# Perceiver block: long-context cross-attention, latent attention and gated mixture of experts

A Trainium2 kernel in raw Bass, and a series of changes to it. Each change is traced through the code, then its result is given.

The kernel splits weights, queries and 4,416 context columns, taken in nine chunks, into high and low parts: the scalar queue copies the high part, and `pool` or `dve` subtracts it to leave the low part. The tensor queue projects keys and values, then four head pairs of 35 key tiles each go through scores, a subtracted maximum, an exponential in an eight-slot ring and sums in PSUM. While one pair is attended, the keys and maxima (`look`) of the next are prepared. The attention result is projected and added to the residual, and a second attention and nine gated feed-forward passes follow. Every engine has its own queue, and only semaphore counts order one engine against another and guard the eight PSUM banks.

## The inputs

The reference program's inputs, by name, type and shape:

~~~text
x: float32 [1, 256, 256]
ctx_768: float32 [1, 4096, 192]
L0_xattn_prompt: float32 [1, 64, 256]
L0_xattn_w_prompt: float32 [256, 192]
L0_xattn_w_img: float32 [256, 192]
L0_xattn_w_q: float32 [256, 512]
L0_xattn_w_k: float32 [192, 512]
L0_xattn_w_v: float32 [192, 512]
L0_xattn_w_out: float32 [512, 256]
L0_xattn_b_out: float32 [256]
L0_attn_Wq_down: float32 [256, 1024]
L0_attn_Wk_down: float32 [256, 1024]
L0_attn_Wv_down: float32 [256, 1024]
L0_attn_Wq_up_c: float32 [64, 8]
L0_attn_Wq_up_e: float32 [64, 8]
L0_attn_Wk_up_c: float32 [64, 8]
L0_attn_Wk_up_e: float32 [64, 8]
L0_attn_Wv_up: float32 [64, 16]
L0_attn_Wc: float32 [256, 256]
L0_ffn_gate_w: float32 [256, 8]
L0_ffn_base_wgu: float32 [256, 1408]
L0_ffn_base_wd: float32 [704, 256]
L0_ffn_exp_wgu: float32 [8, 256, 1408]
L0_ffn_exp_wd: float32 [8, 704, 256]
~~~

## The kernel

This version passes the check below. Parts that the changes do not touch are left out, as marked.

~~~python
import math
from contextlib import ExitStack
import numpy as np
import concourse.bass as bass
from concourse import mybir
F32 = mybir.dt.float32
F32R = mybir.dt.float32r
ALU = mybir.AluOpType
ACT = mybir.ActivationFunctionType
AX_X = mybir.AxisListType.X
P = 128
T, C = 256, 256
TT, CC = T // P, C // P
D_CTX = 192
REST = D_CTX - P
N_CTX, N_PROMPT = 4096, 64
KEYS = N_CTX + N_PROMPT + T
JT = (KEYS + P - 1) // P
CHUNK = 512
NCH = (KEYS + CHUNK - 1) // CHUNK
XH, XD = 8, 64
PAIRS = XH // 2
AH, AL, AD = 16, 64, 16
AG = AH // 4
WPAD = C + 16
E, I = 8, 704
IFULL, ITAIL = I // P, I % P
ICH = IFULL + 1
EPS = 1e-5
NEG = -1e30
def keys_of(c):
    return min(CHUNK, KEYS - c * CHUNK)
def tiles_of(c):
    return range(4 * c, min(4 * c + 4, JT))
def rows_of(jt):
    return min(P, KEYS - jt * P)
def place(p, c):
    return p * NCH + (c if p == 0 else (c + 1) % NCH)
RAW = ((0, 1), (1, 2), (2, 4), (4, 6), (6, 8))
KEYS_AT = {0: NCH - 1} | {4 * c + 3: c for c in range(NCH - 1)}
LOOKS_AT = {}
# ... lines 42 to 45 left out
LAG = 3
VG = [(_jt, min(_jt + 2, JT)) for _jt in range(0, JT, 2)]
def values_at(n):
    g, odd = divmod(n - JT - LAG - 2, 2)
    return g if not odd and 0 <= g < len(VG) else None
def rope_tables():
# ... lines 52 to 57 left out
    for r in range(4):
# ... lines 59 to 61 left out
        tab[swapped, :T] = sin.T * np.tile(np.float32([-1, 1]), half // 2)[:, None]
# ... lines 63 to 66 left out
def perceiver(nc, x, ctxT, promptT, w_prompt, w_img, w_q, w_k, w_v, w_out, b_out, wdT, ups, w_c,
              gate_w, base_wgu, base_wd, exp_wgu, exp_wd, rope, out):
    with ExitStack() as stack:
        sem_of = {}
        def sem(name):
            sem_of[name] = stack.enter_context(nc.semaphore(name))
            return sem_of[name]
        top = [0]
        def at(name, shape, dt, offset=None):
            size = int(np.prod(shape[1:])) * 4
            if offset is None:
                offset = base + top[0]
                top[0] += (size + 31) // 32 * 32
            return nc.alloc_sbuf_tensor_at(name, shape, dt, offset=offset)
        def psum(name):
            return stack.enter_context(nc.psum_tensor(name, [P, 512], F32))
# ... lines 83 to 89 left out
        c1l = at("c1l", [P, KEYS], F32R)
        cr = at("cr", [P, KEYS], F32R)
        ks8 = at("ks8", [P, 2, 2, KEYS - N_CTX], F32R)
        qs_at = base + top[0]
# ... lines 94 to 101 left out
        ident = at("ident", [P, P], F32)
        mask = at("mask", [P, 2 * P], F32)
        ones = at("ones", [P, P], F32)
        onesr = at("onesr", [P, P], F32R)
        gsel = at("gsel", [P, XD], F32)
        RING = 8
        ering_at = base + top[0]
        ering = at("ering", [P, RING, 512], F32)
        mb_at = base + top[0]
        mb = at("mb", [P, 2, 512], F32)
        xn = at("xn", [P, TT, C], F32, mb_at)
        xnT = at("xnT", [P, CC, T], F32, mb_at + TT * C * 4)
        den = at("den", [P, 512], F32)
        pvs = at("pvs", [P, T], F32)
        rden = at("rden", [P, T], F32)
        diag_at = base + top[0]
        diag = at("diag", [P, 512], F32R)
        ot_at = base + top[0]
        ot = at("ot", [P, PAIRS, T], F32)
        xs = at("xs", [P, TT, C], F32)
        bb = at("bb", [P, C], F32)
        mx = at("mx", [P, 4, NCH], F32)
        m4 = at("m4", [P, 2, 4], F32)
        st = at("st", [P, TT, 6], F32)
        ag = at("ag", [P, TT, 2], F32)
# ... lines 127 to 139 left out
        def staged(name, shape):
            stage[0] += int(np.prod(shape[1:])) * 4
            assert stage[0] <= v_at
            return at(name, shape, F32, stage[0] - int(np.prod(shape[1:])) * 4)
# ... lines 144 to 154 left out
        SLOT = (CC * 2 * I + ICH * C) * 4
# ... lines 156 to 176 left out
        NSLOT = 4
# ... lines 178 to 181 left out
        def expert_buffer(name, shape, dt=F32R):
            ffn[0] += int(np.prod(shape[1:])) * 4
            assert ffn[0] <= ident_at
            return at(name, shape, dt, ffn[0] - int(np.prod(shape[1:])) * 4)
# ... lines 186 to 212 left out
        cw = at("cw", [P, TT, 8], F32, cw_at + 544)
        bank = [psum(f"bank{i}") for i in range(8)]
        ST, PJ, PR, PV, DEN = bank[0:3], bank[3], bank[4:6], bank[6], bank[7]
        XT = PR
# ... lines 217 to 220 left out
        wc_in, wc_zero = sem("wc_in"), sem("wc_zero")
        wout_in = sem("wout_in")
        out_done, tab_in, gsel_ready = sem("out_done"), sem("tab_in"), sem("gsel_ready")
        const_ready, bd_zero, bd_ready = sem("const_ready"), sem("bd_zero"), sem("bd_ready")
        fold_done, fold_out = sem("fold_done"), sem("fold_out")
        ln_ready, sd_ready, xn_ready, xt_done, xt_ready = (
            sem("ln_ready"), sem("sd_ready"), sem("xn_ready"), sem("xt_done"), sem("xt_ready"))
        dchain = sem("dchain")
        qp_done, qh_ready, ql_ready = sem("qp_done"), sem("qh_ready"), sem("ql_ready")
        xc_done = sem("xc_done")
        whi, wlo = sem("whi"), sem("wlo")
        chi, c1lo, c1lo8, crlo = sem("chi"), sem("c1lo"), sem("c1lo8"), sem("crlo")
        crlo_v = sem("crlo_v")
        vp_done, vp_out = sem("vp_done"), sem("vp_out")
        kp_done, khi, klo = sem("kp_done"), sem("khi"), sem("klo")
        pr_done, pr_max = sem("pr_done"), sem("pr_max")
        dg_ready, mb_done, mb_ready = sem("dg_ready"), sem("mb_done"), sem("mb_ready")
        st_done, mid_ready, e_ready, pv_done = sem("st_done"), sem("mid_ready"), sem("e_ready"), sem("pv_done")
        rden_ready = sem("rden_ready")
        dsp_ready = sem("dsp_ready")
        quad_done = sem("quad_done")
        den_out, pv_out, db_done, ot_ready = sem("den_out"), sem("pv_out"), sem("db_done"), sem("ot_ready")
        xo_done, xb_ready = sem("xo_done"), sem("xb_ready")
        kb_done, k2_ready = sem("kb_done"), sem("k2_ready")
        qk_done, qk_ready, v2_done, v2_ready = sem("qk_done"), sem("qk_ready"), sem("v2_done"), sem("v2_ready")
# ... lines 246 to 257 left out
        def takes(what, release, count):
            st_at[what] = len(st_free)
            st_free.append((release, count))
# ... lines 261 to 271 left out
        def st_bank(*what):
            return ST[st_at[what] % 3]
        def key_cols(p, h, rows, lo, hi):
            if lo >= N_CTX:
                return ks8[rows, p % 2, h, lo - N_CTX:hi - N_CTX]
            return ks[rows, h, lo:hi]
        QP = (PV, DEN)
        def of_head(q, i, h):
            return q[:, 4 * i:4 * i + 4, :].rearrange("p (a two) t -> p a two t", two=2)[:, :, h, :]
        def quads(n):
            return n // JT * ((JT + 3) // 4) + n % JT // 4 + 1
        ALL = slice(0, P)
        LOOK_ORDER = [(c, k) for j in sorted(LOOKS_AT) for c, k in LOOKS_AT[j]]
        def looked(p, c, k):
            return 4 * NCH * p + (4 * c + k if p == 0 else LOOK_ORDER.index((c, k)))
        def expert(e):
            return (base_wgu, base_wd) if e == 0 else (exp_wgu[e - 1], exp_wd[e - 1])
        def GU(n):
            return bank[n % 6]
        def Y(e, tt):
            return bank[6 + (e + (tt if e == E else 0)) % 2][:, tt * C:(tt + 1) * C]
        def gate_up_pieces(e, main, tail):
            raw = wgu[e % NSLOT]
            return ((raw[:, :, 0:2 * P], main[e % 2][:, :, 0:2 * P]),
                    (raw[:, :, 2 * P:IFULL * P], main[e % 2][:, :, 2 * P:IFULL * P]),
                    (raw[:, :, IFULL * P:I], tail[e % 2][:, :, :]))
        def pt_dst(i):
            return pt[:, :, :].rearrange("p h k -> p (h k)")[:, 512 * i:512 * i + 512]
        @block.sync
        def _(sp):
            sp.dma_start(xs[:, :, :], x.rearrange("(t p) c -> p t c", p=P)).then_inc(x_in, 16)
            sp.dma_start(wq[:, :, :], w_q.rearrange("(a p) n -> p a n", p=P)).then_inc(qw_in, 16)
            def context_in(i):
                a, b = RAW[i]
                for part in range(2):
                    rows = P if part == 0 else REST
                    sp.dma_start(raw[0:rows, a:b, part, :],
                                 ctxT[part * P:part * P + rows, a * CHUNK:b * CHUNK].rearrange(
                                     "p (c k) -> p c k", k=CHUNK)).then_inc(raw_in[i], 16)
            def key_value_weights(i, w, arrived):
                sp.dma_start(wraw[:, 2 * i, :], w[0:P, :]).then_inc(arrived, 16)
                for half in range(2):
                    sp.dma_start(wraw[64 * half:64 * half + REST, 2 * i + 1, :], w[P:D_CTX, :]).then_inc(arrived, 16)
            key_value_weights(0, w_k, kw_in)
            context_in(0)
# ... lines 317 to 336 left out
            sp.wait_ge(vp_out, 2 * len(VG))
            sp.dma_start(wout[:, :, :], w_out.rearrange("(a p) c -> p a c", p=P)).then_inc(wout_in, 16)
            for e in range(E + 1):
                s = e % NSLOT
                if e == 0:
                    sp.wait_ge(pv_done, PAIRS * JT)
                    sp.dma_start(tab[:, :], rope).then_inc(tab_in, 16)
                if e >= NSLOT:
# ... lines 345 to 357 left out
        def _(pool):
            pool.memset(ident[:], 0.0).then_inc(const_ready, 1)
            pool.memset(mask[:], 0.0).then_inc(const_ready, 1)
            pool.memset(ones[:], 1.0).then_inc(const_ready, 1)
            pool.memset(epst[:], EPS).then_inc(const_ready, 1)
            for e in range(E):
                pool.memset(iota8[:, e:e + 1], float(e)).then_inc(const_ready, 1)
            pool.wait_ge(const_ready, 4 + E)
            pool.affine_select(out=ident[:, :], in_=ident[:, :], compare_op=ALU.not_equal, fill=1.0, base=0,
                               pattern=[[-1, P]], channel_multiplier=1).then_inc(const_ready, 1)
            pool.affine_select(out=mask[:, P:2 * P], in_=mask[:, P:2 * P], compare_op=ALU.is_ge, fill=NEG, base=0,
                               pattern=[[-1, P]], channel_multiplier=1).then_inc(const_ready, 1)
            for c in range(NCH - 1):
                cols = slice(c * CHUNK, (c + 1) * CHUNK)
                pool.wait_ge(chi, 2 * c + 1)
                if c >= 2:
                    pool.wait_ge(crlo, c - 1)
                pool.tensor_tensor(c1l[:, cols], raw[:, c, 0, :], c1h[:, cols].bitcast(F32),
                                   ALU.subtract).then_inc(c1lo, 1)
                if c:
                    pool.wait_ge(chi, 2 * c + 2)
                    pool.wait_ge(c1lo, c + 1)
                    pool.tensor_tensor(cr[REST:P, cols], raw[0:REST, c, 1, :], cr[0:REST, cols].bitcast(F32),
                                       ALU.subtract).then_inc(crlo, 1)
            pool.wait_ge(pv_done, PAIRS * JT)
            pool.memset(v2[:, :, C:WPAD], 0.0).then_inc(wc_zero, 1)
            pool.memset(wc[:, :, :], 0.0).then_inc(wc_zero, 1)
            pool.wait_ge(quad_done, quads(PAIRS * JT - 1))
            for r in range(4):
                pool.memset(q2m[:, r, :, :], 0.0).then_inc(q2m_zero, 1)
            pool.wait_ge(wc_zero, 2)
            for r in range(4):
                pool.dma_start(wc[32 * r:32 * r + AD, :, :],
                               w_c.rearrange("(g r d) c -> r d g c", g=AG, r=4)[r]).then_inc(wc_in, 16)
            for e in range(E + 1):
                pool.wait_ge(wdh, e + 1)
                if e >= 2:
                    pool.wait_ge(yd_done, TT * (e - 1))
                pool.tensor_tensor(wd_l[e % 2][:, :, :], wd[e % NSLOT][:, :, :], wd_h[e % 2][:, :, :].bitcast(F32),
                                   ALU.subtract).then_inc(wdl, 1)
        CONST = 6 + E
        @block.scalar
        def _(act):
            def ln_root(n):
                for tt in range(TT):
                    act.wait_ge(ln_ready, TT * n + tt + 1)
                    act.activation(sd[:, tt:tt + 1], ag[:, tt, 1:2], ACT.Sqrt, bias=epst[:, 0:1]).then_inc(sd_ready, 1)
            def load_table(function):
                act.activation(spare[:, :], epst[:, :], function)
            def xt_copy(n, ct, xnT):
                act.wait_ge(xt_done, CC * n + ct + 1)
                act.activation(xnT[:, ct, :], XT[ct][:, 0:T], ACT.Copy).then_inc(xt_ready, 1)
# ... lines 410 to 413 left out
            def weights_hi(i):
                act.wait_ge((kw_in, vw_in)[i], 48)
                for k, w in enumerate(((wk1h, wkrh), (wv1h, wvrh))[i]):
                    act.activation(w[:, :], wraw[:, 2 * i + k, :], ACT.Copy).then_inc(whi, 1)
            def queries_hi(i):
                act.wait_ge(qp_done, i + 1)
                for h in range(2):
                    for half in range(2):
                        rows, to = slice(64 * h, 64 * h + 64), slice(64 * half, 64 * half + 64)
                        act.activation(of_head(qh, i, h)[to], QP[i][rows, :].rearrange("p (a t) -> p a t", a=2),
                                       ACT.Copy).then_inc(qh_ready, 1)
            def context_hi(c):
                cols = slice(c * CHUNK, c * CHUNK + keys_of(c))
                if c < NCH - 1:
                    act.wait_ge(raw_in[[a <= c < b for a, b in RAW].index(True)], 32)
                    first, rest = raw[:, c, 0, :], raw[0:REST, c, 1, :]
                else:
                    act.wait_ge(xc_done, 1)
                    first, rest = PV[:, 0:keys_of(c)], DEN[0:REST, 0:keys_of(c)]
                act.activation(c1h[:, cols], first, ACT.Copy).then_inc(chi, 1)
                act.activation(cr[0:REST, cols], rest, ACT.Copy).then_inc(chi, 1)
            weights_hi(0)
            context_hi(0)
            weights_hi(1)
            def values_out(half, g):
                a, b = VG[g]
                act.wait_ge(vp_done, half * len(VG) + g + 1)
                if half == 0:
                    c = min(a // 4, NCH - 2)
                    act.wait_ge(*((crlo, c) if c else (crlo_v, 1)))
                    act.wait_ge(c1lo, c + 1)
                ps = st_bank("values", half, g)
                r = rows_of(b - 1)
                act.activation(v[0:r, a:b, :], ps[0:r, 0:256 * (b - a)].rearrange("p (j d) -> p j d", d=4 * XD),
                               ACT.Copy).then_inc(vp_out, 1)
            def keys_hi(p, c, h):
                w = keys_of(c)
                rows = slice(64 * h, 64 * h + 64)
                act.wait_ge(kp_done, place(p, c) + 1)
                act.activation(key_cols(p, h, rows, c * CHUNK, c * CHUNK + w), PJ[rows, 0:w], ACT.Copy).then_inc(khi, 1)
            def mb_copy(p):
                act.wait_ge(mb_done, p + 1)
                if p >= 2:
                    act.wait_ge(mid_ready, JT * (p - 1))
                act.activation(mb[:, p % 2, :], PR[0][:, :], ACT.Copy).then_inc(mb_ready, 1)
            for c in range(NCH):
                if c + 1 < NCH:
                    context_hi(c + 1)
                if c == 2:
                    queries_hi(1)
                keys_hi(0, c, 0)
                keys_hi(0, c, 1)
                if c == 0:
                    queries_hi(0)
                for g in range(2 * c, min(2 * c + 2, len(VG))):
                    values_out(0, g)
            for i in range(5):
                w, half = divmod(i, 2)
                act.wait_ge(fold_done, i + 1)
                act.activation(wdt_s[:, w, 2 * half:2 * half + 2, :], st_bank("fold", i)[:, :].rearrange("p (g c) -> p g c", g=2),
                               ACT.Copy).then_inc(fold_out, 1)
            for i, dst in enumerate((weff["q"][:, 0, :], weff["q"][:, 1, :], weff["k"][:, 0, :], weff["k"][:, 1, :],
                                     weff["v"][:, :, :].rearrange("p a c -> p (a c)"))):
                act.wait_ge(fold_done, 5 + i + 1)
                act.activation(dst, st_bank("fold", 5 + i)[:, :], ACT.Copy).then_inc(fold_out, 1)
            mb_copy(0)
            def exp_tile(n):
                r = rows_of(n % JT)
                act.wait_ge(mid_ready, n + 1)
                e = ering[0:r, n % RING, :]
                act.activation(e, e, ACT.Exp, scale=XD ** -0.5).then_inc(e_ready, 1)
            def sums_out(p):
                act.wait_ge(pv_done, JT * (p + 1))
                if p:
                    act.wait_ge(ot_ready, p)
                act.activation(pvs[:, :], PV[:, 0:T], ACT.Copy).then_inc(pv_out, 1)
            for n in range(PAIRS * JT):
                p, j = divmod(n, JT)
                ahead = p + 1 < PAIRS
                if j == 0 and p:
                    mb_copy(p)
                if j == 0 and ahead:
                    keys_hi(p + 1, NCH - 1, 0)
                    keys_hi(p + 1, NCH - 1, 1)
                if ahead and j and j % 4 == 0:
                    keys_hi(p + 1, j // 4 - 1, 0)
                exp_tile(n)
# ... lines 501 to 510 left out
            def gate_up_hi(e, k):
# ... lines 512 to 515 left out
                raw, part = gate_up_pieces(e, gu_h, gt_h)[k]
                act.activation(part, raw, ACT.Copy).then_inc(guh, 1)
            load_table(ACT.Sqrt)
            act.wait_ge(pv_done, PAIRS * JT)
            for m, src in ((mask4[:, :, :], mask[:, P:2 * P].rearrange("p (a k) -> p a k", a=1).broadcast_to([P, 4, P])),
                           (mask2[:, :, :], mask[:, :].rearrange("p (a k) -> p a k", a=1).broadcast_to([P, 2, 2 * P])),
# ... lines 522 to 534 left out
            act.wait_ge(v2_done, 1)
            act.activation(v2[:, :, 0:C], bank[4][:, :].rearrange("p (t c) -> p t c", t=TT), ACT.Copy).then_inc(v2_ready, 1)
            for b in range(12):
                heads, w = heads_of(b)
# ... lines 539 to 545 left out
            for i in TP_BY_ACT:
                act.wait_ge(tp_done, i + 1)
                act.activation(pt_dst(i), bank[TP_BANK[i]][:, :], ACT.Copy).then_inc(tpa, 1)
            gate_up_hi(0, 0)
            gate_up_hi(0, 1)
# ... lines 551 to 583 left out
        def _(dve):
            chain = [0]
            def link(ins):
                chain[0] += 1
                ins.then_inc(dchain, 1)
                dve.wait_ge(dchain, chain[0])
            def layernorm(n, src, xn, added=None, added_done=None):
# ... lines 591 to 596 left out
                for tt in range(TT):
                    dve.wait_ge(sd_ready, TT * n + tt + 1)
                    link(dve.reciprocal(rs[:, tt:tt + 1], sd[:, tt:tt + 1]))
                    dve.tensor_scalar(xn[:, tt, :], src[:, tt, :], ag[:, tt, 0:1], rs[:, tt:tt + 1],
                                      ALU.subtract, ALU.mult).then_inc(xn_ready, 1)
            for bd in (bdq, bdk, bdv):
                dve.memset(bd[:], 0.0).then_inc(bd_zero, 1)
# ... lines 604 to 608 left out
            def weights_lo(i):
                for k, (w, h) in enumerate((((wk1l, wk1h), (wkrl, wkrh)), ((wv1l, wv1h), (wvrl, wvrh)))[i]):
                    dve.wait_ge(whi, 2 * i + k + 1)
                    dve.tensor_tensor(w[:, :], wraw[:, 2 * i + k, :], h[:, :].bitcast(F32), ALU.subtract).then_inc(wlo, 1)
            def queries_lo(i, k):
                h, half = divmod(k, 2)
                rows, to = slice(64 * h, 64 * h + 64), slice(64 * half, 64 * half + 64)
                dve.wait_ge(qh_ready, 4 * i + 4)
                dve.tensor_tensor(of_head(ql, i, h)[to], QP[i][rows, :].rearrange("p (a t) -> p a t", a=2),
                                  of_head(qh, i, h)[rows].bitcast(F32), ALU.subtract).then_inc(ql_ready, 1)
            def context_lo(c):
                w = keys_of(c)
                cols = slice(c * CHUNK, c * CHUNK + w)
                dve.wait_ge(chi, 2 * c + 2)
                rest = raw[0:REST, c, 1, :] if c < NCH - 1 else DEN[0:REST, 0:w]
                dve.tensor_tensor(cr[REST:P, cols], rest, cr[0:REST, cols].bitcast(F32), ALU.subtract).then_inc(crlo_v, 1)
                if c == NCH - 1:
                    dve.tensor_tensor(c1l[:, cols], PV[:, 0:w], c1h[:, cols].bitcast(F32), ALU.subtract).then_inc(c1lo8, 1)
            weights_lo(0)
            context_lo(0)
            weights_lo(1)
            def keys_lo(p, c, h):
                w = keys_of(c)
                rows, other = slice(64 * h, 64 * h + 64), slice(64 - 64 * h, 128 - 64 * h)
                lo, hi = c * CHUNK, c * CHUNK + w
                dve.wait_ge(khi, 2 * place(p, c) + h + 1)
                dve.tensor_tensor(key_cols(p, h, other, lo, hi), PJ[rows, 0:w],
                                  key_cols(p, h, rows, lo, hi).bitcast(F32), ALU.subtract).then_inc(klo, 1)
            def look_max(p, c, k):
                dve.wait_ge(pr_done, looked(p, c, k) + 1)
                dve.tensor_reduce(mx[:, k, c:c + 1], PR[k % 2][:, 0:keys_of(c)], AX_X, ALU.max).then_inc(pr_max, 1)
            def pair_max(p):
                dve.wait_ge(pr_max, 4 * NCH * (p + 1))
                link(dve.tensor_reduce(m4[:, p % 2, :], mx[:, :, :], AX_X, ALU.max))
                if p:
                    dve.wait_ge(mb_done, p)
                for k in range(4):
                    dve.tensor_scalar(diag[:, k * P:(k + 1) * P], ident[:, :], m4[:, p % 2, k:k + 1], None,
                                      ALU.mult).then_inc(dg_ready, 1)
            def up_projections():
                dve.wait_ge(const_ready, CONST)
                dve.wait_ge(up_in, 16 * 10)
                for bd in (bdq, bdk):
                    for k in range(2):
                        dst = bd[:, :, 16:24].rearrange("p h (m two) -> p h m two", two=2)
                        src = bd[:, :, 8:16].rearrange("p h (m two) -> p h m two", two=2)
                        dve.tensor_copy(dst[:, :, :, k], src[:, :, :, 1 - k]).then_inc(bd_ready, 1)
                dve.tensor_copy(onesr[:, :], ones[:, :]).then_inc(gsel_ready, 1)
            for c in range(NCH):
                if c + 1 == NCH - 1:
                    context_lo(c + 1)
                if 1 <= c < 3:
                    for k in range(2 * c - 2, 2 * c):
                        queries_lo(0, k)
                elif 3 <= c < 7:
                    queries_lo(1, c - 3)
                    if c == 6:
                        up_projections()
                if c >= 1:
                    look_max(0, c - 1, 0)
                keys_lo(0, c, 0)
                keys_lo(0, c, 1)
                if c >= 1:
                    for k in range(1, 4):
                        look_max(0, c - 1, k)
            for k in range(4):
                look_max(0, NCH - 1, k)
            pair_max(0)
            dve.wait_ge(misc_in, 32)
            dve.wait_ge(xn_ready, TT)
            for tt in range(TT):
                link(dve.tensor_tensor(xs[:, tt, :], xs[:, tt, :], bb[:, :], ALU.add))
            def sub_tile(n):
# ... lines 682 to 690 left out
                dve.tensor_tensor(ering[0:r, n % RING, :], st_bank("scores", n)[0:r, :], mb[0:r, p % 2, :],
                                  ALU.subtract).then_inc(mid_ready, 1)
            def den_copy(p):
                dve.wait_ge(quad_done, quads(JT * (p + 1) - 1))
                if p:
                    dve.wait_ge(db_done, p)
                dve.tensor_copy(den[:, :], DEN[:, :]).then_inc(den_out, 1)
            def invert(p, part):
                if part == 0:
# ... lines 700 to 704 left out
                else:
                    link(ins)
                    dve.wait_ge(rden_ready, 3 * (p + 1))
                    dve.wait_ge(pv_out, p + 1)
                    dve.tensor_tensor(ot[:, p, :], pvs[:, :], rden[:, :], ALU.mult).then_inc(ot_ready, 1)
            def normalise_last():
                p = PAIRS - 1
                dve.wait_ge(db_done, p + 1)
                for tt in range(TT):
                    q = slice(tt * P, (tt + 1) * P)
                    link(dve.reciprocal(rden[:, q], st_bank("den", p)[:, q]))
                    if tt == 0:
                        dve.wait_ge(pv_out, p + 1)
                    dve.tensor_tensor(ot[:, p, q], pvs[:, q], rden[:, q], ALU.mult).then_inc(ot_ready, 1)
            for n in range(PAIRS * JT):
                p, j = divmod(n, JT)
# ... lines 721 to 742 left out
            for i in range(4):
                dve.wait_ge(qk_done, i + 1)
                table = tab[:, 0:T].rearrange("p (g t) -> p g t", g=1).broadcast_to([P, 2, T])
                dve.tensor_tensor((kb if i < 2 else q2)[:, 2 * (i % 2):2 * (i % 2) + 2, :],
                                  bank[i][:, :].rearrange("p (g t) -> p g t", g=2), table, ALU.mult).then_inc(qk_ready, 1)
            dve.wait_ge(qk_ready, 4)
            dve.wait_ge(q2m_zero, 4)
            for r in (0, 2):
                dve.tensor_copy(q2m[32 * r:32 * r + 32, r, :, :], q2[32 * r:32 * r + 32, :, :]).then_inc(q2_ready, 1)
            def gate_up_lo(e, k):
                dve.wait_ge(guh, 3 * e + k + 1)
                if k == 0 and e >= 2:
                    dve.wait_ge(gu_done, ICH * (e - 1))
                raw, part = gate_up_pieces(e, gu_l, gt_l)[k]
                dve.tensor_tensor(part, raw, gate_up_pieces(e, gu_h, gt_h)[k][1].bitcast(F32),
                                  ALU.subtract).then_inc(gul, 1)
            def bank_maxima(b):
                heads, w = heads_of(b)
                o, n = first_of(b), len(heads)
                dve.wait_ge(s2_done, b + 1)
                link(dve.tensor_reduce(mx2[:, o:o + n], bank[S2_BANK[b]][:, :].rearrange("p (h k) -> p h k", k=w), AX_X, ALU.max))
                dve.tensor_scalar(nb2[:, o:o + n], mx2[:, o:o + n], -AD ** -0.5, None, ALU.mult).then_inc(nb2_ready, 1)
            def transposed_out(i):
                dve.wait_ge(tp_done, i + 1)
                dve.tensor_copy(pt_dst(i), bank[TP_BANK[i]][:, :]).then_inc(tpd, 1)
            def reciprocals(rd):
                dve.wait_ge(p2_ready, 4 * rd + 4)
# ... lines 770 to 791 left out
            dve.wait_ge(xh_ready, 1)
            dve.tensor_tensor(xl[:, 0, :], XT[0][:, 0:T], xh[:, 0, :].bitcast(F32), ALU.subtract).then_inc(xl_ready, 1)
            dve.wait_ge(xh_ready, 2)
            dve.tensor_tensor(xl[:, 1, :], XT[1][:, 0:T], xh[:, 1, :].bitcast(F32), ALU.subtract).then_inc(xl_ready, 1)
            def router_logits():
                dve.wait_ge(lg_done, 1)
                link(dve.tensor_copy(lg[:, :, :], bank[7][:, 0:TT * E].rearrange("p (t e) -> p t e", t=TT)))
                for tt in range(TT):
                    link(dve.max(t8[:, tt, :], lg[:, tt, :]))
                dve.tensor_scalar(ng[:, :], t8[:, :, 0], -1.0, None, ALU.mult).then_inc(ng_ready, 1)
# ... lines 802 to 817 left out
            def hidden(e, i):
                n = e * ICH + i
                dve.wait_ge(sg_ready, n + 1)
                if i == 0 and e >= 2:
                    dve.wait_ge(yd_done, TT * (e - 1))
                h = hid[:, n % 2, :]
                if i < IFULL:
                    link(dve.tensor_tensor(h, GU(n)[:, T:2 * T], sg[:, n % 2, :], ALU.mult))
                    link(dve.tensor_copy(hid_h[e % 2][:, i, :], h))
                    dve.tensor_tensor(hid_l[e % 2][:, i, :], h, hid_h[e % 2][:, i, :].bitcast(F32),
                                      ALU.subtract).then_inc(hid_ready, 1)
                else:
                    h, hi = h[0:ITAIL], hid_h[e % 2][0:ITAIL, i, :]
                    link(dve.tensor_tensor(h, GU(n)[ITAIL:P, 0:T], sg[ITAIL:P, n % 2, :], ALU.mult))
                    link(dve.tensor_copy(hi, h))
                    dve.tensor_tensor(hid_h[e % 2][ITAIL:P, i, :], h, hi.bitcast(F32), ALU.subtract).then_inc(hid_ready, 1)
            def add_expert(e):
                if e:
                    dve.wait_ge(acc_ready, TT * e)
                for tt in range(TT):
                    dve.wait_ge(yd_done, TT * e + (tt + 1 if e == E else TT))
                    y = Y(e, tt)
                    if e == 0:
                        dve.tensor_tensor(acc[:, tt, :], y, xs[:, tt, :], ALU.add).then_inc(acc_ready, 1)
                    else:
                        dve.scalar_tensor_tensor(out=acc[:, tt, :], in0=y, scalar=cw[:, tt, e - 1:e],
                                                 in1=acc[:, tt, :], op0=ALU.mult, op1=ALU.add).then_inc(acc_ready, 1)
            for e in range(E + 1):
                for i in range(ICH):
                    hidden(e, i)
                    if i < 3 and e < E:
                        gate_up_lo(e + 1, i)
                    if i == (3 if e < E else 0) and e >= 2:
                        add_expert(e - 2)
                    if e == 1 and i == 3:
                        router_logits()
                    if e == 2 and i == 2:
                        router_weights()
            add_expert(E - 1)
            add_expert(E)
        @block.tensor
        def _(pe):
            mm = pe.matmul
            def transposed(n, xn):
                for tt in range(TT):
                    pe.wait_ge(xn_ready, TT * n + tt + 1)
                    for ct in range(CC):
                        ins = pe.transpose(XT[ct][:, tt * P:(tt + 1) * P], xn[:, tt, ct * P:(ct + 1) * P], ident[:, :])
                        if tt == TT - 1:
                            ins.then_inc(xt_done, 1)
# ... lines 868 to 870 left out
            pe.wait_ge(xt_ready, CC)
            for p in range(PAIRS):
                for ct in range(CC):
                    ins = mm(QP[p // 2][:, (p % 2) * T:(p % 2 + 1) * T], wq[:, ct, p * P:(p + 1) * P], xnT0[:, ct, :],
# ... lines 875 to 877 left out
            def last_context():
                pe.wait_ge(ql_ready, 8)
                pe.wait_ge(cw_in, 48)
                for ps, lo, n in ((PV, 0, P), (DEN, P, REST)):
                    for o, w, rhs, width in ((0, wprm, prm, N_PROMPT), (N_PROMPT, wimg, xnT0, T)):
                        for ct in range(CC):
                            ins = mm(ps[0:n, o:o + width], w[:, ct, lo:lo + n], rhs[:, ct, :],
                                     start=(ct == 0), stop=(ct == CC - 1))
                ins.then_inc(xc_done, 1)
            def st_wait(*what):
                i = st_at[what]
                if i >= 3:
                    pe.wait_ge(*st_free[i - 3])
# ... lines 891 to 903 left out
            def keys(p, c):
                w = keys_of(c)
                chunk = slice(c * CHUNK, c * CHUNK + w)
                cols = slice(p * P, (p + 1) * P)
                if place(p, c):
                    pe.wait_ge(khi, 2 * place(p, c))
                    pe.wait_ge(klo, 2 * place(p, c))
                terms = ((wk1h, c1h), (wk1h, c1l), (wk1l, c1h), (wkrh, cr), (wkrl, cr))
                for t, (s, m) in enumerate(terms):
                    ins = mm(PJ[:, 0:w], s[:, cols], m[:, chunk], start=(t == 0), stop=(t == len(terms) - 1))
                ins.then_inc(kp_done, 1)
            def look(p, c, k):
                h, qt = divmod(k, 2)
                i = looked(p, c, k)
                pe.wait_ge(khi, 2 * place(p, c) + h + 1)
                pe.wait_ge(klo, 2 * place(p, c) + h + 1)
                if i >= 2:
                    pe.wait_ge(pr_max, i - 1)
                if p and i == 4 * NCH * p:
                    pe.wait_ge(mb_ready, p)
                mm(PR[k % 2][:, 0:keys_of(c)], qh[:, 2 * p + h, qt * P:(qt + 1) * P],
                   key_cols(p, h, ALL, c * CHUNK, c * CHUNK + keys_of(c)), start=True, stop=True).then_inc(pr_done, 1)
            def spread_max(p):
                pe.wait_ge(dg_ready, 4 * (p + 1))
                mm(PR[0][:, :], onesr[:, :], diag[:, :], start=True, stop=True).then_inc(mb_done, 1)
            def fold(i):
                if i == 0:
# ... lines 931 to 934 left out
                if i < 4:
                    w, half = divmod(i, 2)
                    for k in range(4 * half, 4 * half + 4):
                        o = ps[64 * (k % 2):64 * (k % 2) + 64, (k // 2 % 2) * C:(k // 2 % 2 + 1) * C]
                        ins = mm(o, (bdq, bdk)[w][:, :, :].rearrange("p h d -> p (h d)"), wdt_s[:, w, k, :], start=True, stop=True)
                elif i == 4:
                    for k in range(8):
                        o = ps[32 * (k % 4):32 * (k % 4) + 32, (k // 4) * C:(k // 4 + 1) * C]
                        ins = mm(o, bdv[:, :, :].rearrange("p h d -> p (h d)"), wdt_s[:, 2, k, :], start=True, stop=True)
                else:
                    w, ct = divmod(i - 5, 2)
                    pe.wait_ge(fold_out, (2, 2, 4, 4, 5)[i - 5])
                    for b in range(4):
                        g, c = (b, ct) if i < 9 else (b % 2, b // 2)
                        ins = pe.transpose(ps[:, b * P:(b + 1) * P], wdt_s[:, w, g, c * P:(c + 1) * P], ident[:, :])
                ins.then_inc(fold_done, 1)
            pe.wait_ge(wlo, 2)
            for c in range(NCH):
                if c == NCH - 2:
                    last_context()
                pe.wait_ge(*((crlo_v, 1 + c // (NCH - 1)) if c in (0, NCH - 1) else (crlo, c)))
                if c < NCH - 1:
                    pe.wait_ge(c1lo, c + 1)
                else:
                    pe.wait_ge(c1lo8, 1)
                keys(0, c)
                if c == 0:
                    pe.wait_ge(wlo, 4)
                else:
                    if c == 1:
                        pe.wait_ge(qh_ready, 4)
                    look(0, c - 1, 0)
                values(0, 2 * c)
                if c >= 1:
                    look(0, c - 1, 1)
                if 2 * c + 1 < len(VG):
                    values(0, 2 * c + 1)
                if c >= 1:
                    look(0, c - 1, 2)
                    look(0, c - 1, 3)
            pe.wait_ge(gsel_ready, 5)
            for k in range(4):
                look(0, NCH - 1, k)
                fold(k)
            fold(4)
# ... lines 980 to 994 left out
            def attend(n):
                p, jt = divmod(n, JT)
                r = rows_of(jt)
                pe.wait_ge(e_ready, n + 1)
                if jt == 0 and p:
                    pe.wait_ge(pv_out, p)
                if p == 2:
                    pe.wait_ge(vp_out, len(VG) + jt // 2 + 1)
                e = ering[0:r, n % RING, :]
                for h in range(2):
                    d0 = (p % 2) * P + h * XD
                    ins = mm(PV[64 * h:64 * h + 64, 0:T], v[0:r, jt, d0:d0 + XD], e[:, h * T:(h + 1) * T],
                             start=(jt == 0), stop=(jt == JT - 1))
                ins.then_inc(pv_done, 1)
                if jt % 4 == 3 or jt == JT - 1:
                    if jt == 3 and p:
                        pe.wait_ge(den_out, p)
                    for t in range(jt - jt % 4, jt + 1):
                        r, g = rows_of(t), t % 4
                        ins = mm(DEN[32 * g:32 * g + 32, :], ones[0:r, 0:32], ering[0:r, (p * JT + t) % RING, :],
                                 start=(t < 4), stop=(t + 4 >= JT))
                    ins.then_inc(quad_done, 1)
            def spread_den(p):
                st_wait("den", p)
                pe.wait_ge(den_out, p + 1)
                for h in range(2):
                    ins = mm(st_bank("den", p)[64 * h:64 * h + 64, 0:T], gsel[:, :], den[:, h * T:(h + 1) * T],
                             start=True, stop=True)
                ins.then_inc(db_done, 1)
            for n in range(PAIRS * JT):
                p, j = divmod(n, JT)
                scores(n)
                if values_at(n) is not None:
                    values(1, values_at(n))
                if j == LAG + 1 and p:
                    spread_den(p - 1)
                if p + 1 < PAIRS:
                    if j in KEYS_AT:
                        keys(p + 1, KEYS_AT[j])
                if j == 0 and p:
                    spread_max(p)
                if n >= LAG:
                    attend(n - LAG)
                if p + 1 < PAIRS:
                    for c, k in LOOKS_AT.get(j, ()):
                        look(p + 1, c, k)
            for n in range(PAIRS * JT - LAG, PAIRS * JT):
                attend(n)
            spread_den(PAIRS - 1)
            pe.wait_ge(wout_in, 16)
            for tt in range(TT):
                for p in range(PAIRS):
                    pe.wait_ge(ot_ready, p + 1 if p + 1 < PAIRS else PAIRS + tt)
                    ins = mm((PJ, DEN)[tt][:, 0:C], ot[:, p, tt * P:(tt + 1) * P], wout[:, p, :],
                             start=(p == 0), stop=(p == PAIRS - 1))
                ins.then_inc(xo_done, 1)
            transposed(1, xn)
            pe.wait_ge(xt_ready, CC + 1)
            pe.wait_ge(xt1_ready, 1)
            for i, (nm, g0) in enumerate((("k", 0), ("k", 2), ("q", 0), ("q", 2))):
                for g in (g0, g0 + 1):
                    for ct in range(CC):
                        ins = mm(bank[i][:, (g - g0) * T:(g - g0 + 1) * T], weff[nm][:, ct, g * P:(g + 1) * P], xnT[:, ct, :],
                                 start=(ct == 0), stop=(ct == CC - 1))
                ins.then_inc(qk_done, 1)
            for i in range(2):
                pe.wait_ge(qk_ready, i + 1)
                mm(bank[5 + i][:, :], tab[:, T:T + P], kb[:, 2 * i:2 * i + 2, :].rearrange("p g t -> p (g t)"),
                   start=True, stop=True).then_inc(kb_done, 1)
            for tt in range(TT):
                for ct in range(CC):
                    ins = mm(bank[4][:, tt * C:(tt + 1) * C], xnT[:, ct, tt * P:(tt + 1) * P], weff["v"][:, ct, 0:C],
                             start=(ct == 0), stop=(ct == CC - 1))
            ins.then_inc(v2_done, 1)
# ... lines 1069 to 1071 left out
            for b in range(12):
                heads, w = heads_of(b)
                r, qt = b % 4, 0 if b < 4 else 1
                if b < 4:
                    pe.wait_ge(*((q2_ready, r // 2 + 1) if r % 2 == 0 else (q2m_ready, r // 2 + 1)))
                elif b < 8:
                    pe.wait_ge(v2_ready, 1)
                else:
# ... lines 1080 to 1087 left out
            def copied_out(b):
                by_act = sum(i <= b for i in TP_BY_ACT)
                if by_act:
                    pe.wait_ge(tpa, by_act)
                pe.wait_ge(tpd, b + 1 - by_act)
# ... lines 1093 to 1200 left out
TP_BY_ACT = (3, 5, 7, 9, 11)
TP_BANK = [4 + b for b in range(4)] + [b for b in range(4)] + [4 + b for b in range(4)]
def heads_of(b):
    gs, w = (((0, 1, 2, 3), P), ((0, 1), 2 * P), ((2, 3), 2 * P))[b // 4]
    return [4 * g + b % 4 for g in gs], w
def first_of(b):
    return (0, 16, 24)[b // 4] + (b % 4) * len(heads_of(b)[0])
BLOCK_AT = {}
# ... lines 1209 to 1212 left out
def kernel(**inputs):
# ... lines 1214 to 1231 left out
    ap = {k: nc.dram_tensor(k, a.shape, F32, kind="ExternalInput").ap() for k, a in arrays.items()}
    out = nc.dram_tensor("out", (T, C), F32, kind="ExternalOutput").ap()
# ... lines 1234 to 1239 left out
~~~

## The check

Each version is built for the chip and then run in the instruction-level simulator with its race detector on. The run must end, and the outputs must be finite and agree with the reference within bounds. A version can fail by a data race (a PSUM bank conflict among them), a semaphore race, a deadlock, NaN or inf, wrong values, a read of memory that it has not written, or a refusal by the build. The simulator fills memory that was never written with NaN and refuses most reads of bytes that still belong to an earlier tile.

## Change 1, to the kernel above

~~~diff
--- before.py
+++ after.py
@@ -1031,13 +1031,12 @@
                 if p + 1 < PAIRS:
                     if j in KEYS_AT:
                         keys(p + 1, KEYS_AT[j])
+                    for c, k in LOOKS_AT.get(j, ()):
+                        look(p + 1, c, k)
                 if j == 0 and p:
                     spread_max(p)
                 if n >= LAG:
                     attend(n - LAG)
-                if p + 1 < PAIRS:
-                    for c, k in LOOKS_AT.get(j, ()):
-                        look(p + 1, c, k)
             for n in range(PAIRS * JT - LAG, PAIRS * JT):
                 attend(n)
             spread_den(PAIRS - 1)
@@ -1045,7 +1044,7 @@
             for tt in range(TT):
                 for p in range(PAIRS):
                     pe.wait_ge(ot_ready, p + 1 if p + 1 < PAIRS else PAIRS + tt)
-                    ins = mm((PJ, DEN)[tt][:, 0:C], ot[:, p, tt * P:(tt + 1) * P], wout[:, p, :],
+                    ins = mm((PJ, bank[0])[tt][:, 0:C], ot[:, p, tt * P:(tt + 1) * P], wout[:, p, :],
                              start=(p == 0), stop=(p == PAIRS - 1))
                 ins.then_inc(xo_done, 1)
             transposed(1, xn)
~~~

The change issues the `look` calls of pair p + 1 before `spread_max` and `attend` in each step of the tensor queue, and sends the second output projection to `bank[0]` instead of `DEN`. Two things are to be checked: whether every `look` can have its waits met, and `PR` stays ordered, ahead of `spread_max` and `attend`, and whether the reader behind `xo_done` takes that projection from `bank[0]`.

`look` waits on `khi`, `klo`, `pr_max` at `i - 1` and, for the first look of pair p + 1, `mb_ready` at p + 1. In this loop `spread_max(p)` is issued only at j == 0, so a look of any later step still follows it. It writes `PR[0]` after `pair_max(p)`, which waits for `pr_max` at 36 * (p + 1). Counts order `PR`; the second hunk decides.

`bank[0]` is `ST[0]`. `st_bank` serves 36 values, 10 folds, 140 scores and 4 dens, 190 places; `("den", 3)` is issued last, at index 189, and 189 % 3 = 0. `normalise_last` raises `ot_ready` to 4 with tt = 0, then runs the `reciprocal` over columns 128 to 255 of that bank. The projection's tt = 1 pass begins with `ot_ready` at 1, already met, and can write `bank[0]` during that read; only its fourth matmul waits for 5. The Trainium skill's PSUM page forbids two engines on one bank and quadrant at once.

No hunk touches the reader, which still takes `DEN`; those wrong values would show only when outputs are compared, after this race.

Verdict: it fails with a data race.

Result: the version failed with a data race.

~~~text
PsumBankConflict: PSUM bank conflict (core 0): PE WRITE(bank0) and the earlier DVE READ(bank0) both use PSUM bank 0, partitions 0-31, and nothing orders them: the earlier instruction is DVE instruction #436 and engine PE is only synchronized with DVE instructions through #435. Two engines may not access one 2048-byte PSUM bank within the same 32-partition quadrant at the same time, reads included and whether or not their bytes overlap (here partitions 0-127 on DVE and 0-127 on PE): the bank is one single-ported RAM per partition and the hardware does not arbitrate. On trn2 the NEFF runs to completion and NRT reports TRAINIUM_NC_ERROR_TYPE_PSUM_COLLISION (NRT_EXEC_COMPLETED_WITH_ERR, code 1004), a colliding read can return corrupted data and a colliding Activation or DVE write is mostly dropped; measured for every pairing of a PE write, an Activation read or write and a DVE read or write in one block, clean across quadrants and across banks. Order the two with a semaphore wait, or put them on different banks. (neuron-cc's scheduler fences such pairs, in a pass concourse does not run; Tile serializes the accesses to each PSUM bank.)
[cut]
~~~

## Change 2, to the kernel above

This one passes the check and is taken as given; a later change starts from it.

~~~diff
--- before.py
+++ after.py
@@ -111,6 +111,7 @@
         mb = at("mb", [P, 2, 512], F32)
         xn = at("xn", [P, TT, C], F32, mb_at)
         xnT = at("xnT", [P, CC, T], F32, mb_at + TT * C * 4)
+        diag = at("diag", [P, 512], F32R)
         den = at("den", [P, 512], F32)
         pvs = at("pvs", [P, T], F32)
         rden = at("rden", [P, T], F32)
@@ -230,7 +231,6 @@
         xc_done = sem("xc_done")
         whi, wlo = sem("whi"), sem("wlo")
         chi, c1lo, c1lo8, crlo = sem("chi"), sem("c1lo"), sem("c1lo8"), sem("crlo")
-        crlo_v = sem("crlo_v")
         vp_done, vp_out = sem("vp_done"), sem("vp_out")
         kp_done, khi, klo = sem("kp_done"), sem("khi"), sem("klo")
         pr_done, pr_max = sem("pr_done"), sem("pr_max")
@@ -370,15 +370,8 @@
             for c in range(NCH - 1):
                 cols = slice(c * CHUNK, (c + 1) * CHUNK)
                 pool.wait_ge(chi, 2 * c + 1)
-                if c >= 2:
-                    pool.wait_ge(crlo, c - 1)
                 pool.tensor_tensor(c1l[:, cols], raw[:, c, 0, :], c1h[:, cols].bitcast(F32),
                                    ALU.subtract).then_inc(c1lo, 1)
-                if c:
-                    pool.wait_ge(chi, 2 * c + 2)
-                    pool.wait_ge(c1lo, c + 1)
-                    pool.tensor_tensor(cr[REST:P, cols], raw[0:REST, c, 1, :], cr[0:REST, cols].bitcast(F32),
-                                       ALU.subtract).then_inc(crlo, 1)
             pool.wait_ge(pv_done, PAIRS * JT)
             pool.memset(v2[:, :, C:WPAD], 0.0).then_inc(wc_zero, 1)
             pool.memset(wc[:, :, :], 0.0).then_inc(wc_zero, 1)
@@ -433,6 +426,7 @@
                 act.activation(c1h[:, cols], first, ACT.Copy).then_inc(chi, 1)
                 act.activation(cr[0:REST, cols], rest, ACT.Copy).then_inc(chi, 1)
             weights_hi(0)
+            queries_hi(0)
             context_hi(0)
             weights_hi(1)
             def values_out(half, g):
@@ -440,7 +434,7 @@
                 act.wait_ge(vp_done, half * len(VG) + g + 1)
                 if half == 0:
                     c = min(a // 4, NCH - 2)
-                    act.wait_ge(*((crlo, c) if c else (crlo_v, 1)))
+                    act.wait_ge(crlo, c + 1)
                     act.wait_ge(c1lo, c + 1)
                 ps = st_bank("values", half, g)
                 r = rows_of(b - 1)
@@ -459,12 +453,10 @@
             for c in range(NCH):
                 if c + 1 < NCH:
                     context_hi(c + 1)
-                if c == 2:
+                if c == 1:
                     queries_hi(1)
                 keys_hi(0, c, 0)
                 keys_hi(0, c, 1)
-                if c == 0:
-                    queries_hi(0)
                 for g in range(2 * c, min(2 * c + 2, len(VG))):
                     values_out(0, g)
             for i in range(5):
@@ -621,7 +613,7 @@
                 cols = slice(c * CHUNK, c * CHUNK + w)
                 dve.wait_ge(chi, 2 * c + 2)
                 rest = raw[0:REST, c, 1, :] if c < NCH - 1 else DEN[0:REST, 0:w]
-                dve.tensor_tensor(cr[REST:P, cols], rest, cr[0:REST, cols].bitcast(F32), ALU.subtract).then_inc(crlo_v, 1)
+                dve.tensor_tensor(cr[REST:P, cols], rest, cr[0:REST, cols].bitcast(F32), ALU.subtract).then_inc(crlo, 1)
                 if c == NCH - 1:
                     dve.tensor_tensor(c1l[:, cols], PV[:, 0:w], c1h[:, cols].bitcast(F32), ALU.subtract).then_inc(c1lo8, 1)
             weights_lo(0)
@@ -655,15 +647,15 @@
                         dve.tensor_copy(dst[:, :, :, k], src[:, :, :, 1 - k]).then_inc(bd_ready, 1)
                 dve.tensor_copy(onesr[:, :], ones[:, :]).then_inc(gsel_ready, 1)
             for c in range(NCH):
-                if c + 1 == NCH - 1:
+                if c + 1 < NCH:
                     context_lo(c + 1)
-                if 1 <= c < 3:
-                    for k in range(2 * c - 2, 2 * c):
+                if c < 2:
+                    for k in range(2 * c, 2 * c + 2):
                         queries_lo(0, k)
-                elif 3 <= c < 7:
-                    queries_lo(1, c - 3)
-                    if c == 6:
-                        up_projections()
+                elif c < 6:
+                    queries_lo(1, c - 2)
+                elif c == 6:
+                    up_projections()
                 if c >= 1:
                     look_max(0, c - 1, 0)
                 keys_lo(0, c, 0)
@@ -847,7 +839,7 @@
                     hidden(e, i)
                     if i < 3 and e < E:
                         gate_up_lo(e + 1, i)
-                    if i == (3 if e < E else 0) and e >= 2:
+                    if i == 3 and e >= 2:
                         add_expert(e - 2)
                     if e == 1 and i == 3:
                         router_logits()
@@ -952,7 +944,7 @@
             for c in range(NCH):
                 if c == NCH - 2:
                     last_context()
-                pe.wait_ge(*((crlo_v, 1 + c // (NCH - 1)) if c in (0, NCH - 1) else (crlo, c)))
+                pe.wait_ge(crlo, c + 1)
                 if c < NCH - 1:
                     pe.wait_ge(c1lo, c + 1)
                 else:
@@ -1031,13 +1023,12 @@
                 if p + 1 < PAIRS:
                     if j in KEYS_AT:
                         keys(p + 1, KEYS_AT[j])
+                    for c, k in LOOKS_AT.get(j, ()):
+                        look(p + 1, c, k)
                 if j == 0 and p:
                     spread_max(p)
                 if n >= LAG:
                     attend(n - LAG)
-                if p + 1 < PAIRS:
-                    for c, k in LOOKS_AT.get(j, ()):
-                        look(p + 1, c, k)
             for n in range(PAIRS * JT - LAG, PAIRS * JT):
                 attend(n)
             spread_den(PAIRS - 1)
~~~

## Change 3, on top of change 2

~~~diff
--- before.py
+++ after.py
@@ -111,7 +111,6 @@
         mb = at("mb", [P, 2, 512], F32)
         xn = at("xn", [P, TT, C], F32, mb_at)
         xnT = at("xnT", [P, CC, T], F32, mb_at + TT * C * 4)
-        diag = at("diag", [P, 512], F32R)
         den = at("den", [P, 512], F32)
         pvs = at("pvs", [P, T], F32)
         rden = at("rden", [P, T], F32)
~~~

The change removes the first of the two `diag` allocations, so that `den`, `pvs`, `rden` and the buffers allocated after them start 2 KiB lower. Two things are to be checked: whether every buffer placed by a saved offset such as `ot_at` stays clear of live data, and whether the remaining `diag` is the one that `pair_max` writes and `spread_max` reads.

`at` advances `top[0]` by 512 * 4 = 2,048 bytes for the removed line, and `diag_at` and `ot_at` are `base + top[0]` taken where they stand. Buffers and saved offsets behind the line therefore move down together and keep their distances. Ahead of it, `mb` takes 4,096 bytes, which `xn` and `xnT` at `mb_at` fill with 2,048 each, so `den` starts exactly where `xnT` ends. The allocation lines are now those of the kernel printed above, so an overlay that starts ahead of the line covers the same bytes as there.

In the version it starts from, `perceiver` binds `diag` twice, with only `den`, `pvs`, `rden` and `diag_at` between, none of which uses it. `pair_max` and `spread_max` run later and take the last binding, which is the one that stays. `pair_max(p)` raises `dg_ready` by 4, `spread_max(p)` waits for `4 * (p + 1)`, and for p > 0 the next overwrite waits for `mb_done` at p. No instruction wrote or read the removed 2,048 bytes through the first `diag`.

Verdict: it passes the check.

Result: the version passed the check.

## Change 4, to the kernel above

~~~diff
--- before.py
+++ after.py
@@ -370,8 +370,6 @@
             for c in range(NCH - 1):
                 cols = slice(c * CHUNK, (c + 1) * CHUNK)
                 pool.wait_ge(chi, 2 * c + 1)
-                if c >= 2:
-                    pool.wait_ge(crlo, c - 1)
                 pool.tensor_tensor(c1l[:, cols], raw[:, c, 0, :], c1h[:, cols].bitcast(F32),
                                    ALU.subtract).then_inc(c1lo, 1)
                 if c:
~~~

The change removes the wait on `crlo` with which `pool` held back the `c1l` subtraction of chunk c until the `cr` subtraction of chunk c - 1 had finished. Two things are to be checked: whether the `c1l` write touches no bytes that an unfinished `cr` subtraction reads or writes, and whether each count of `crlo` still tells its waiters which chunks of `cr` are complete.

`crlo` is raised only `if c:`, so chunk 1 brings it to 1, and the removed `pool.wait_ge(crlo, c - 1)` stood for the `cr` subtraction of chunk c - 1, the instruction directly ahead. That one reads partitions 0 to 63 on cores 0 to 3 and writes `cr[REST:P, cols]`, partitions 64 to 127. The `c1l` subtraction behind it touches other bytes, but runs on all 128 partitions, with cores 4 to 7 writing 64 to 127.

Cores 4 to 7 have no share of the `cr` instruction, and by the Trainium skill's GPSIMD page a core goes on without waiting for the others. At c = 2 only `chi` at 5 remains. The scalar queue gives it after `values_out(0, 1)`, whose waits are `vp_done` at 2, which the tensor queue gives ahead of its first wait on `crlo`, `crlo_v` at 1 and `c1lo` at 1, not `crlo`. Core 4 can thus write partitions 64 to 79 of `c1l` while core 0 is writing them for chunk 1 of `cr`: an unordered pair.

The counts themselves hold. Every `cr` subtraction on `pool` uses the same four cores in order, so `crlo` at c still means chunks 1 to c.

Verdict: it fails with a data race.

Result: the version failed with a data race.

~~~text
RaceCondition: Serialization hazard (Pool instruction with Q7 core 0 writing SBUF partitions 64-79 then Pool instruction with Q7 core 4 writing SBUF partitions 64-79): the earlier instruction is Pool instruction #22 and engine Pool is only synchronized with Pool instructions through #21 when the current instruction issues; two Q7 cores both reading, or both writing, the same 16 SBUF partitions at the same time can corrupt data and hang the Pool engine (seen on trn2 hardware). Make the Pool engine wait for the earlier instruction's completion before it issues the current one.
Earlier instruction:
I-288 :  PL TensorTensor wait:S[c1lo]>=2 out=[dt.float32r@cr_53_set+283136:[[4416, 64], [1, 512]]] in=[dt.float32@raw_106_set+1536:[[8192, 64], [1, 512]], dt.float32@cr_53_set+512:[[4416, 64], [1, 512]]] op=AluOpType.subtract  update:S[crlo]++1
[cut]
~~~
